# A change to a kernel

A Trainium2 kernel in raw Bass. Each change is traced through the code before it is run; then its result is given, and at the end why.

## The kernel

This version passes the check below. Parts that the changes do not touch are left out, as marked.

~~~python
from contextlib import ExitStack
import numpy as np
import concourse.bass as bass
from concourse import mybir
F32 = mybir.dt.float32
F32R = mybir.dt.float32r
BF16 = mybir.dt.bfloat16
U8 = mybir.dt.uint8
ALU = mybir.AluOpType
ACT = mybir.ActivationFunctionType
AX = mybir.AxisListType
P = 128
BATCH, SEQ, HID = 128, 64, 1024
# ... lines 14 to 16 left out
HEADS, HEAD = 8, 64
PART = HEADS * HEAD
HP = HEADS // 2
QKV = 3 * PART
# ... lines 21 to 29 left out
def live(t, steps=PAIRS):
    return not isinstance(t, int) or 0 <= t < steps
# ... lines 32 to 36 left out
def run_steps(eng, step, first, loop_from, loop_to, last):
    for s in range(first, loop_from):
        step(s // 2, s % 2)
    with eng.Fori(loop_from // 2, loop_to // 2) as r:
        step(r, 0)
        step(r, 1)
    for s in range(loop_to, last + 1):
        step(s // 2, s % 2)
def build(nc, x, cond, fside, w0, b0, w1, b1, w2, b2, experts, bias_k,
# ... lines 46 to 48 left out
    exp_d = nc.dram_tensor("exp_d", [PARTS, P, SEQ * SEQ // OG], BF16, kind="Internal").ap()
# ... lines 50 to 52 left out
    vals_d = nc.dram_tensor("vals_d", [PAIRS, P, HP * P], F32, kind="Internal").ap()
    x1_d = nc.dram_tensor("x1_d", [PAIRS, P, HID], F32, kind="Internal").ap()
    with ExitStack() as whole:
        def sb(name, shape, dt=F32):
            return whole.enter_context(nc.sbuf_tensor(name, shape, dt))
        ident = sb("ident", [P, P])
        with ExitStack() as setup:
            setup_tiles = setup_tensors(nc, setup)
        late = Late()
        late.wo_rows = sb("wo_rows", [P, PH, PART])
        late.kernel_u8 = sb("kernel_u8", [P, PH, HID], U8)
        late.conv_rows = sb("conv_rows", [SEQ, GC, TAPS])
        late.bo = sb("bo_sb", [P, HID])
        late.scale = sb("scale_sb", [P, 1])
        late.conv_pad = sb("conv_pad", [SEQ, CK, GC])
        late.conv = sb("conv", [P, PH, BG, GC])
        with ExitStack() as weights:
            w_hi = weights.enter_context(nc.sbuf_tensor("w_hi", [P, HC, QKV], F32R))
            w_lo = weights.enter_context(nc.sbuf_tensor("w_lo", [P, HC, QKV], F32R))
        late.wo_hi = sb("wo_hi", [P, HP, HID], F32R)
        late.wo_lo = sb("wo_lo", [P, HP, HID], F32R)
        late.bands = sb("bands", [P, 2, GROUPS, P])
        late.vals = sb("vals_in", [P, 2, HP, P])
        late.x_sb = sb("x_res", [P, 2, HID])
        attend(nc, x_rows, cond, fside, w0, b0, w1, b1, w2, b2, experts, bias_k, ctx_w, w_qkv, b_qkv,
               w_o, b_o, conv_w, ffn_k, ffn_scale, ident, setup_tiles, late, w_hi, w_lo, exp_d, mix_d, aggb_d, convb_d, vals_d)
        feed_forward(nc, x_rows, ident, late, convb_d, vals_d, x1_d, out_rows)
class Late:
    pass
class Setup:
    pass
# ... lines 84 to 92 stand in the diff
MIXES = SEQ * SEQ // BANK
def setup_tensors(nc, stack):
    def sb(name, shape, dt=F32):
        return stack.enter_context(nc.sbuf_tensor(name, shape, dt))
    s = Setup()
    s.tri = sb("tri", [P, P])
    s.cond = sb("cond_sb", [BATCH, P])
    s.w0 = sb("w0_sb", [P, P])
    s.w1 = sb("w1_sb", [P, P])
    s.w2 = sb("w2_sb", [P, EXPERTS])
    s.b0 = sb("b0_sb", [P, 1])
    s.b1 = sb("b1_sb", [P, 1])
    s.b2 = sb("b2_sb", [BATCH, EXPERTS])
    s.bias_k = sb("bk_sb", [EXPERTS, SEQ])
# ... lines 107 to 113 stand in the diff
    s.cond_t = sb("cond_t", [P, BATCH])
    s.ctxw_t = sb("ctxw_t", [P, SEQ])
    s.h1 = sb("h1", [P, BATCH])
    s.h2 = sb("h2", [P, BATCH])
    s.logits = sb("logits", [BATCH, EXPERTS])
    s.neg_max = sb("neg_max", [BATCH, 1])
    s.att_sum = sb("att_sum", [BATCH, 1])
    s.att_inv = sb("att_inv", [BATCH, 1])
    s.att_e = sb("att_e", [BATCH, EXPERTS])
    s.att = sb("att", [BATCH, EXPERTS])
    s.att_split = sb("att_split", [BATCH, 2, EXPERTS], BF16)
    s.att_rest = sb("att_rest", [BATCH, EXPERTS])
    s.att_parts = sb("att_parts", [BATCH, PARTS, PARTS, EXPERTS])
    s.att_t = sb("att_t", [EXPERTS, BATCH])
    s.att_parts_t = sb("att_parts_t", [KS, BATCH], BF16)
    s.aggb = sb("aggb", [BATCH, SEQ])
    s.convb = sb("convb", [BATCH, SEQ])
    s.mix = sb("mix", [BATCH, MIX_SLOTS, BANK])
    return s
def attend(nc, x_rows, cond, fside, w0, b0, w1, b1, w2, b2, experts, bias_k, ctx_w, w_qkv, b_qkv,
           w_o, b_o, conv_w, ffn_k, ffn_scale, ident, st, late, w_hi, w_lo, exp_d, mix_d, aggb_d, convb_d, vals_d):
    with ExitStack() as ctx:
        def sb(name, shape, dt=F32):
            return ctx.enter_context(nc.sbuf_tensor(name, shape, dt))
        def bank(name):
            return ctx.enter_context(nc.psum_tensor(name, [P, BANK], F32))
        def sem(name):
            return ctx.enter_context(nc.semaphore(name))
        sb("weights_rest", [P, 2 * HC * QKV - (2 * HP * HID + 2 * GROUPS * P + 2 * HP * P + 2 * HID)])
        mask = sb("mask", [P, SEQ])
        masked = sb("masked", [P, SEQ])
        qk_bias = sb("qk_bias", [P, 2 * HP])
        v_bias = sb("v_bias", [P, PART])
# ... lines 147 to 152 left out
        v_sb = sb("v_sb", [P, 2, PART])
        qk_t = sb("qk_t", [P, 2 * HP, 2 * P])
        scores = sb("scores", [P, HEADS, SEQ])
        row_max = sb("row_max", [P, HEADS])
        exps = sb("exps", [P, HEADS, SEQ])
# ... lines 158 to 160 left out
        probs_t = sb("probs_t", [P, HEADS, P])
        vals = sb("vals", [P, 2, HP, P])
# ... lines 163 to 165 left out
        vals_ps = [bank("vals_ps0"), bank("vals_ps1")]
        inputs_in = [sem("inputs_in0"), sem("inputs_in1")]
        bias_in, cleared = sem("bias_in"), sem("cleared")
        y_acc, y_added, y_high, y_low = sem("y_acc"), sem("y_added"), sem("y_high"), sem("y_low")
        qkv_acc, qkv_out = sem("qkv_acc"), sem("qkv_out")
        scores_acc, scores_cut, scores_masked = sem("scores_acc"), sem("scores_cut"), sem("scores_masked")
        maxed, shifted, exped, summed, inverted = (sem("maxed"), sem("shifted"), sem("exped"), sem("summed"),
                                                   sem("inverted"))
        probs_ready, probs_turned, probs_t_out = sem("probs_ready"), sem("probs_turned"), sem("probs_t_out")
        vals_acc, vals_out = sem("vals_acc"), sem("vals_out")
        vals_stored = [sem("vals_stored0"), sem("vals_stored1")]
        FIRST, LOOP, ENDS, LAST = -1, 2, QUADS - 2, QUADS
        cond_in, w0_in, w1_in, w2_in, biases_in, experts_in = (sem("cond_in"), sem("w0_in"), sem("w1_in"), sem("w2_in"),
                                                               sem("biases_in"), sem("experts_in"))
        experts_split, parts_stored, parts_in = sem("experts_split"), sem("parts_stored"), sem("parts_in")
        rows_in = [sem(f"rows_in{n}") for n in range(WB)]
        zeroed, consts, masks = sem("zeroed"), sem("consts"), sem("masks")
        chain_pe, chain_act, chain_dve = sem("chain_pe"), sem("chain_act"), sem("chain_dve")
        mix_acc, mix_out = sem("mix_acc"), [sem("mix_out0"), sem("mix_out1")]
        mix_stored = [sem(f"mix_stored{n}") for n in range(MIX_SLOTS)]
        biases_stored, late_in = sem("biases_stored"), sem("late_in")
        attn_first = sem("attn_first")
        wo_turned, wo_high, wo_low = sem("wo_turned"), sem("wo_high"), sem("wo_low")
        pad_zero, padded = sem("pad_zero"), sem("padded")
        bands_turned, bands_out = sem("bands_turned"), sem("bands_out")
        wo_ps = qkv_ps
        wt_acc, wt_hi, wt_lo = sem("wt_acc"), sem("wt_hi"), sem("wt_lo")
# ... lines 193 to 209 stand in the diff
            f, half = n // 2, n % 2
            return w[:, 4 * half:4 * half + 4, f * P:(f + 1) * P]
        with nc.Block() as block:
            @block.sync
            def _(sp):
                def load_first_attention():
                    sp.wait_ge(qkv_acc, 6 * QUADS)
                    for n in range(2):
                        sp.wait_ge(vals_stored[n], 16)
                        sp.dma_start(late.vals[:, n, :, :].rearrange("p a n -> p (a n)"), vals_d[n]).then_inc(attn_first, 16)
                        sp.dma_start(late.x_sb[:, n, :], x_rows[n]).then_inc(attn_first, 16)
                def load_tile(f):
                    if f >= WB:
                        sp.wait_ge(wt_acc, 2 * (f - WB + 1))
                    sp.dma_start(w_rows[f % WB], w_qkv[f * P:(f + 1) * P, :]).then_inc(rows_in[f % WB], 16)
                def load_small(*loads):
                    for dst, src, done in loads:
                        sp.dma_start(dst, src).then_inc(done, 16)
                def store_mixed(n):
                    sp.wait_ge(mix_out[n % 2], n // 2 + 1)
                    sp.dma_start(mix_d.rearrange("b i o -> b (i o)")[:, n * BANK:(n + 1) * BANK],
                                 st.mix[:, n % MIX_SLOTS, :]).then_inc(mix_stored[n % MIX_SLOTS], 16)
                def load_late():
                    sp.wait_ge(wt_acc, 2 * FT)
                    for dst, src in ((late.wo_rows[:, :, :], w_o.rearrange("(j p) n -> j p n", p=PH)),
                                     (late.kernel_u8[:, :, :], ffn_k.rearrange("(j p) f -> j p f", p=PH)),
# ... lines 236 to 239 left out
                def load_x(t, r, c):
                    if live(t - 2):
                        sp.wait_ge(y_added, 2 * (t - 1))
                    sp.dma_start(x_sb[:, c, :], x_rows[t]).then_inc(inputs_in[c], 16)
# ... lines 244 to 248 left out
                def store(t, r, c):
                    sp.wait_ge(vals_out, t + 1)
                    sp.dma_start(vals_d[t], vals[:, c, :, :].rearrange("p a n -> p (a n)")).then_inc(vals_stored[c], 16)
                def step(r, c):
                    q = at(r, c, 0)[0]
                    for e in range(2):
                        if live(q + 2, QUADS):
                            load_x(*pair(q + 2, e))
                            load_mix(*pair(q + 2, e))
                        if live(q - 1, QUADS):
                            store(*pair(q - 1, e))
                        if isinstance(q, int) and q == QUADS and e == 0:
                            load_first_attention()
                    if isinstance(q, int) and q == 0:
                        load_late()
                mix_pairs = mix_d.rearrange("(t b) i o -> t (b i) o", b=2)
                load_small((st.cond[:, :], cond, cond_in),
                           (st.experts[:, :], experts.rearrange("k (g o) i a -> (k g) (o i a)", g=OG), experts_in),
                           (st.w0[:, :], w0, w0_in),
                           (st.b0[:, :], b0.rearrange("(p a) -> p a", a=1), w0_in))
                load_tile(0)
                load_small((st.w1[:, :], w1, w1_in),
                           (st.b1[:, :], b1.rearrange("(p a) -> p a", a=1), w1_in),
                           (st.w2[:, :], w2, w2_in),
                           (st.b2[:, :], b2.rearrange("(a k) -> a k", a=1).to_broadcast([BATCH, EXPERTS]), w2_in))
                load_tile(1)
                for part in range(PARTS):
                    sp.wait_ge(experts_split, (1, 3, 4)[part])
                    sp.dma_start(exp_d[part], st.exp_split[:, part, :]).then_inc(parts_stored, 16)
                load_small((st.ctx_w[:, :], ctx_w, biases_in),
                           (st.bias_k[:, :], bias_k, biases_in),
                           (st.fside[:, :], fside.rearrange("(a k) -> a k", a=1).to_broadcast([BATCH, SEQ]), biases_in))
                load_tile(2)
                sp.wait_ge(parts_stored, 16 * PARTS)
                for part in range(PARTS):
                    sp.dma_start(st.exp_parts[part * KS // PARTS:(part + 1) * KS // PARTS, :, :].rearrange("k o i -> k (o i)"),
                                 exp_d.rearrange("h (k g) x -> (h k) (g x)", g=OG)).then_inc(parts_in, 16)
                for f in range(3, 8):
                    load_tile(f)
                for n in range(MIXES):
                    store_mixed(n)
                    if n == 3:
                        load_x(0, 0, 0)
                    if n == 5:
# ... lines 293 to 298 stand in the diff
                for n in range(MIX_SLOTS):
# ... lines 300 to 306 stand in the diff
                             for n in range(2 * HP)],
                           (v_bias[:, :], b_qkv[2 * PART:].rearrange("(a n) -> a n", a=1).to_broadcast([P, PART]), bias_in))
                run_steps(sp, step, FIRST, LOOP, ENDS, LAST)
                sp.wait_ge(late_in, 80)
                sp.wait_ge(attn_first, 64)
                for c in range(2):
                    sp.wait_ge(vals_stored[c], 16 * (PAIRS // 2))
            @block.gpsimd
            def _(pool):
                nc.gpsimd.memset(ident[:, :], 0.0).then_inc(zeroed, 1)
                nc.gpsimd.memset(st.tri[:, :], 1.0).then_inc(zeroed, 1)
                pool.wait_ge(zeroed, 2)
                nc.gpsimd.affine_select(out=ident[:, :], in_=ident[:, :], compare_op=ALU.not_equal, fill=1.0,
                                        base=0, pattern=[[-1, P]], channel_multiplier=1).then_inc(consts, 1)
                nc.gpsimd.affine_select(out=st.tri[:, :], in_=st.tri[:, :], compare_op=ALU.is_ge, fill=0.0,
                                        base=0, pattern=[[-1, P]], channel_multiplier=1).then_inc(consts, 1)
                nc.gpsimd.memset(mix_sb[:, 0, :], 0.0).then_inc(cleared, 1)
                nc.gpsimd.memset(mix_sb[:, 1, :], 0.0).then_inc(cleared, 1)
                nc.gpsimd.memset(probs[:, :, :], 0.0).then_inc(cleared, 1)
                def add_masked(t, r, c):
                    pool.wait_ge(scores_cut, t + 1)
                    nc.gpsimd.tensor_tensor(scores[:, :, :], scores[:, :, :],
                                            masked[:, :].unsqueeze(1).to_broadcast([P, HEADS, SEQ]),
                                            ALU.add).then_inc(scores_masked, 1)
                def low_part(t, r, c, slot):
                    for b in range(2):
                        chunks = slice(4 * b, 4 * b + 4)
# ... lines 334 to 337 left out
                def step(r, c):
                    q = at(r, c, 0)[0]
                    for e in range(2):
                        if live(q - 1, QUADS):
                            add_masked(*pair(q - 1, e))
                        if live(q + 1, QUADS):
                            low_part(*pair(q + 1, e), at(r, c, 1)[2])
                run_steps(pool, step, FIRST, LOOP, ENDS, LAST)
                nc.gpsimd.memset(late.conv_pad[:, :, :], 0.0).then_inc(pad_zero, 1)
            @block.scalar
            def _(act):
# ... lines 349 to 366 left out
                def tile_high(f):
                    for n in (2 * f, 2 * f + 1):
                        act.wait_ge(wt_acc, n + 1)
                        nc.scalar.activation(wt_out(w_hi, n), wt_ps[n % 4][:, :].rearrange("p (q f) -> p q f", q=4),
                                             ACT.Copy).then_inc(wt_hi, 1)
                def values_out(t, r, c):
# ... lines 373 to 375 left out
                    nc.scalar.activation(vals[:, c, :, :], vals_ps[c][:, :].rearrange("p (a n) -> p a n", a=HP),
                                         ACT.Copy).then_inc(vals_out, 1)
                def exponent(t, r, c):
                    act.wait_ge(shifted, t + 1)
                    if live(t - 1):
                        act.wait_ge(probs_ready, t)
                    nc.scalar.activation(exps[:, :, :], scores[:, :, :], ACT.Exp).then_inc(exped, 1)
                def high_part(t, r, c, slot):
                    if live(r - 2, QUADS):
                        act.wait_ge(qkv_acc, 6 * (r - 1))
                    for b in range(2):
                        chunks = slice(4 * b, 4 * b + 4)
                        act.wait_ge(y_added, 2 * t + b + 1)
                        nc.scalar.activation(y_hi[:, slot, chunks, c * P:(c + 1) * P], y_sum[:, chunks, :], ACT.Copy).then_inc(y_high, 1)
                def probs_turned_out(t, r, c):
                    if live(t - 1):
                        act.wait_ge(vals_acc, t)
                    for b in range(2):
                        act.wait_ge(probs_turned, 2 * t + b + 1)
                        nc.scalar.activation(probs_t[:, 4 * b:4 * b + 4, :],
                                             y_ps[b][:, :].rearrange("p (a n) -> p a n", a=4),
                                             ACT.Copy).then_inc(probs_t_out, 1)
                def wo_high_part(*phases):
                    for n in phases:
                        act.wait_ge(wo_turned, n + 1)
                        nc.scalar.activation(late.wo_hi[:, :, n * P:(n + 1) * P],
                                             wo_ps[n % 2][:, :].rearrange("p (a n) -> p a n", a=HP),
                                             ACT.Copy).then_inc(wo_high, 1)
# ... lines 404 to 409 stand in the diff
                        exponent(*pair(q - 1, 0))
                    if ending:
                        wo_high_part(2, 3)
                    if live(q + 1, QUADS):
                        high_part(*pair(q + 1, 0), at(r, c, 1)[2])
                    if live(q - 1, QUADS):
                        probs_turned_out(*pair(q - 1, 0))
                        exponent(*pair(q - 1, 1))
                        values_out(*pair(q - 1, 0))
                    if ending:
                        wo_high_part(4, 5)
                    if live(q + 1, QUADS):
                        high_part(*pair(q + 1, 1), at(r, c, 1)[2])
                    if live(q - 1, QUADS):
                        probs_turned_out(*pair(q - 1, 1))
                        values_out(*pair(q - 1, 1))
                    if ending:
                        wo_high_part(6, 7)
                run_setup(gate, tile_high, step)
                run_steps(act, step, 0, LOOP, ENDS, LAST)
                for d in range(2):
                    act.wait_ge(bands_turned, d + 1)
                    nc.scalar.activation(late.bands[:, d, :, :].rearrange("p g (q o) -> p q g o", q=PH),
                                         wo_ps[(PH + d) % 2][:, :].rearrange("p (q g o) -> p q g o", q=PH, g=GROUPS),
                                         ACT.Copy).then_inc(bands_out, 1)
            @block.vector
            def _(dve):
                dve.wait_ge(consts, 2)
                for b in range(2):
                    rows = slice(SEQ * b, SEQ * b + SEQ)
                    last = nc.vector.tensor_copy(mask[rows, :], st.tri[rows, rows])
                last.then_inc(masks, 1)
                dve.wait_ge(masks, 1)
                nc.vector.tensor_scalar(masked[:, :], mask[:, :], -MASKED, MASKED, ALU.mult, ALU.add).then_inc(masks, 1)
                def gate(k):
                    if k == 0:
                        dve.wait_ge(chain_pe, 1)
                        nc.vector.tensor_copy(st.cond_t[:, :], qkv_ps[0][:, 0:BATCH]).then_inc(chain_dve, 1)
# ... lines 448 to 459 stand in the diff
                        nc.vector.tensor_tensor(st.logits[:, :], qkv_ps[1][:, 0:EXPERTS], st.b2[:, :],
                                                ALU.add).then_inc(chain_dve, 1)
                        dve.wait_ge(chain_dve, 2)
                        nc.vector.tensor_reduce(st.neg_max[:, :], st.logits[:, :], AX.X, ALU.max,
                                                negate=True).then_inc(chain_dve, 1)
                        dve.wait_ge(chain_act, 3)
                        nc.vector.reciprocal(st.att_inv[:, :], st.att_sum[:, :]).then_inc(chain_dve, 1)
                        dve.wait_ge(chain_dve, 4)
                        nc.vector.tensor_scalar(st.att[:, :], st.att_e[:, :], st.att_inv[:, 0:1], None,
                                                ALU.mult).then_inc(chain_dve, 1)
                        dve.wait_ge(chain_dve, 5)
                        nc.vector.tensor_copy(st.att_split[:, 0, :], st.att[:, :]).then_inc(chain_dve, 1)
                        dve.wait_ge(chain_dve, 6)
                        nc.vector.tensor_tensor(st.att_rest[:, :], st.att[:, :], st.att_split[:, 0, :],
                                                ALU.subtract).then_inc(chain_dve, 1)
                        dve.wait_ge(chain_dve, 7)
                        nc.vector.tensor_copy(st.att_split[:, 1, :], st.att_rest[:, :]).then_inc(chain_dve, 1)
                        dve.wait_ge(chain_dve, 8)
                        for part in range(2):
                            nc.vector.tensor_copy(st.att_parts[:, part, :, :],
                                                  st.att_split[:, part, :].unsqueeze(1).to_broadcast([BATCH, PARTS, EXPERTS])
                                                  ).then_inc(chain_dve, 1)
                        nc.vector.tensor_tensor(st.att_parts[:, 2, :, :],
                                                st.att_rest[:, :].unsqueeze(1).to_broadcast([BATCH, PARTS, EXPERTS]),
                                                st.att_split[:, 1, :].unsqueeze(1).to_broadcast([BATCH, PARTS, EXPERTS]),
                                                ALU.subtract).then_inc(chain_dve, 1)
# ... lines 486 to 500 left out
                def tile_low(f):
                    for n in (2 * f, 2 * f + 1):
                        dve.wait_ge(wt_hi, n + 1)
                        nc.vector.tensor_tensor(wt_out(w_lo, n), wt_ps[n % 4][:, :].rearrange("p (q f) -> p q f", q=4),
                                                wt_out(w_hi, n).bitcast(F32), ALU.subtract).then_inc(wt_lo, 1)
                def qk_part_out(q, i):
                    if isinstance(q, int) and q == 0 and i == 0:
                        dve.wait_ge(bias_in, 16 * (2 * HP + 1))
# ... lines 509 to 511 left out
                    nc.vector.tensor_tensor(qk_t[:, 2 * i:2 * i + 2, :],
# ... lines 513 to 515 left out
                def v_out(t, q, e):
# ... lines 517 to 519 left out
                    nc.vector.tensor_tensor(v_sb[:, e, :], qkv_ps[e][:, :], v_bias[:, :], ALU.add).then_inc(qkv_out, 1)
                def wo_low_part(*phases):
                    for n in phases:
                        dve.wait_ge(wo_high, n + 1)
                        nc.vector.tensor_tensor(late.wo_lo[:, :, n * P:(n + 1) * P],
                                                wo_ps[n % 2][:, :].rearrange("p (a n) -> p a n", a=HP),
                                                late.wo_hi[:, :, n * P:(n + 1) * P].bitcast(F32),
                                                ALU.subtract).then_inc(wo_low, 1)
                def softmax(t, r, c):
                    ending = isinstance(t, int) and t >= PAIRS - 2
# ... lines 530 to 532 left out
                    for parity in range(2):
                        last = nc.vector.tensor_tensor(
                            scores[:, HP * parity:HP * parity + HP, :],
                            score_ps[parity][:, c * HP * SEQ:(c + 1) * HP * SEQ].rearrange("p (a f) -> p a f", a=HP),
                            mask[:, :].unsqueeze(1).to_broadcast([P, HP, SEQ]), ALU.mult)
# ... lines 538 to 546 left out
                    dve.wait_ge(exped, t + 1)
                    nc.vector.tensor_reduce(row_sum[:, :], exps[:, :, :], AX.X, ALU.add).then_inc(summed, 1)
                    dve.wait_ge(summed, t + 1)
                    nc.vector.reciprocal(row_inv[:, :], row_sum[:, :]).then_inc(inverted, 1)
                def normalise(t, r, c):
                    dve.wait_ge(inverted, t + 1)
                    if live(t - 1):
                        dve.wait_ge(probs_turned, 2 * t)
                    for b in range(2):
                        half = slice(SEQ * b, SEQ * b + SEQ)
                        for parity in range(2):
                            heads = slice(HP * parity, HP * parity + HP)
                            last = nc.vector.tensor_tensor(
                                probs[half, :, half].rearrange("p (a e) f -> p e a f", e=2)[:, parity],
                                exps[half, heads, :],
                                row_inv[half, heads].unsqueeze(2).to_broadcast([SEQ, HP, SEQ]), ALU.mult)
                    last.then_inc(probs_ready, 1)
                def add_bias(t, r, c):
                    for b in range(2):
                        chunks = slice(4 * b, 4 * b + 4)
                        dve.wait_ge(y_acc, 2 * t + b + 1)
                        if live(t - 1):
                            dve.wait_ge(y_low, 2 * t + b - 1)
                        nc.vector.tensor_tensor(y_sum[:, chunks, :], y_ps[b][:, :].rearrange("p (a n) -> p a n", a=4),
                                                aggb_sb[:, c, :].unsqueeze(1).to_broadcast([P, 4, P]),
                                                ALU.add).then_inc(y_added, 1)
                def step(r, c):
# ... lines 574 to 579 stand in the diff
                    if live(q, QUADS):
                        qk_part_out(q, 1)
                    if live(q + 1, QUADS):
                        add_bias(*pair(q + 1, 0))
                    if live(q - 1, QUADS):
                        softmax(*pair(q - 1, 1))
                    if live(q, QUADS):
                        qk_part_out(q, 2)
                    if live(q - 1, QUADS):
                        normalise(*pair(q - 1, 1))
                    if live(q, QUADS):
                        qk_part_out(q, 3)
                    if live(q + 1, QUADS):
                        add_bias(*pair(q + 1, 1))
                    if live(q, QUADS):
                        v_out(*pair(q, 0))
                        v_out(*pair(q, 1))
                run_setup(gate, tile_low, step)
                dve.wait_ge(cleared, 3)
                run_steps(dve, step, 0, LOOP, ENDS, LAST)
                dve.wait_ge(pad_zero, 1)
                dve.wait_ge(late_in, 80)
                nc.vector.tensor_copy(late.conv_pad[:, 7:7 + TAPS, :],
                                      late.conv_rows[:, :, :].rearrange("o i k -> o k i")).then_inc(padded, 1)
                wo_low_part(4, 5, 6, 7)
            @block.tensor
            def _(pe):
# ... lines 607 to 643 left out
                def turn_tile(f):
                    pe.wait_ge(rows_in[f % WB], 16 * (f // WB + 1))
                    for n in (2 * f, 2 * f + 1):
                        if n >= 4:
                            pe.wait_ge(wt_lo, n - 3)
                        for q in range(4):
                            h = 4 * (n % 2) + q
                            last = pe.transpose(wt_ps[n % 4][:, q * P:(q + 1) * P],
                                                w_rows[f % WB][:, h * P:(h + 1) * P], ident[:, :])
                        last.then_inc(wt_acc, 1)
                def mix_x(t, r, c):
                    if isinstance(t, int) and t == 0:
# ... lines 656 to 667 left out
                def bank_ready(q, i):
                    if isinstance(q, int) and q == 0:
                        pe.wait_ge(wt_lo, min(4 * (i + 1), 2 * FT) if i < 4 else 2 * FT)
                        pe.wait_ge(chain_dve, 16)
                    if not isinstance(q, int) or 6 * q + i >= 2:
# ... lines 673 to 686 left out
                def v_part(q, e, slot):
                    bank_ready(q, 4 + e)
                    n = 0
                    for h in range(HC):
                        for y, w in ((y_hi, w_hi), (y_hi, w_lo), (y_lo, w_hi)):
                            last = pe.matmul(qkv_ps[e][:, :], y[:, slot, h, e * P:(e + 1) * P], w[:, h, 2 * PART:3 * PART],
# ... lines 693 to 695 left out
                def score(t, r, c):
# ... lines 697 to 700 left out
                    for a in range(HP):
                        for b in range(2):
                            rows = slice(SEQ * b, SEQ * b + SEQ)
                            for parity in range(2):
                                head = slice(HEAD * parity, HEAD * parity + HEAD)
                                cols = slice(c * P + SEQ * b, c * P + SEQ * b + SEQ)
                                last = pe.matmul(score_ps[parity][rows, (c * HP + a) * SEQ:(c * HP + a + 1) * SEQ],
                                                 qk_t[head, a, cols], qk_t[head, HP + a, cols], start=True, stop=True)
                    last.then_inc(scores_acc, 1)
                def turn_probs(t, r, c):
                    pe.wait_ge(probs_ready, t + 1)
                    pe.wait_ge(y_added, min(2 * (t + 5), 2 * PAIRS) if isinstance(t, int) else 2 * (t + 5))
# ... lines 713 to 716 left out
                def values(t, r, c):
# ... lines 718 to 721 left out
                    for a in range(HP):
                        for parity in range(2):
                            head = 2 * a + parity
                            last = pe.matmul(vals_ps[c][HEAD * parity:HEAD * parity + HEAD, a * P:(a + 1) * P],
                                             v_sb[:, c, head * HEAD:(head + 1) * HEAD], probs_t[:, head, :],
                                             start=True, stop=True)
                    last.then_inc(vals_acc, 1)
                def turn_wo(*phases):
                    for n in phases:
                        if n == 0:
                            pe.wait_ge(late_in, 80)
                            pe.wait_ge(qkv_out, 6 * QUADS)
                        if n >= 2:
                            pe.wait_ge(wo_low, n - 1)
                        for a in range(HP):
                            last = pe.transpose(wo_ps[n % 2][:, a * P:(a + 1) * P], late.wo_rows[:, n, a * P:(a + 1) * P],
                                                ident[:, :])
                        last.then_inc(wo_turned, 1)
                def turn_bands():
                    pe.wait_ge(padded, 1)
                    for d in range(2):
                        pe.wait_ge(wo_low, PH + d - 1)
                        for q in range(PH):
                            first = 7 + PH * d - q
                            last = pe.transpose(wo_ps[(PH + d) % 2][:, q * SEQ:(q + 1) * SEQ],
                                                late.conv_pad[:, first:first + PH, :].rearrange("o k i -> o (k i)"),
                                                ident[0:SEQ, 0:SEQ])
                        last.then_inc(bands_turned, 1)
                def step(r, c):
# ... lines 751 to 756 stand in the diff
                    if isinstance(q, int) and q == QUADS:
                        turn_wo(0, 1, 2, 3)
                    if live(q, QUADS):
                        qk_part(q, 1, slot)
                    if live(q + 1, QUADS):
                        mix_x(*pair(q + 1, 0))
                    if live(q, QUADS):
                        qk_part(q, 2, slot)
                    if live(q - 1, QUADS):
                        turn_probs(*pair(q - 1, 0))
                    if live(q, QUADS):
                        qk_part(q, 3, slot)
                    if live(q - 1, QUADS):
                        values(*pair(q - 1, 0))
                    if isinstance(q, int) and q == QUADS:
                        turn_wo(4, 5)
                    if live(q + 1, QUADS):
                        mix_x(*pair(q + 1, 1))
                    if live(q, QUADS):
                        v_part(q, 0, slot)
                    if live(q - 1, QUADS):
                        turn_probs(*pair(q - 1, 1))
                    if live(q, QUADS):
                        v_part(q, 1, slot)
                    if live(q - 1, QUADS):
                        values(*pair(q - 1, 1))
                run_setup(gate, turn_tile, step)
                run_steps(pe, step, 0, LOOP, ENDS, LAST)
                turn_wo(6, 7)
                turn_bands()
def feed_forward(nc, x_rows, ident, late, convb_d, vals_d, x1_d, out_rows):
    with ExitStack() as ctx:
        def sb(name, shape, dt=F32):
            return ctx.enter_context(nc.sbuf_tensor(name, shape, dt))
# ... lines 791 to 794 left out
        wo_hi, wo_lo, bands, vals, x_sb = late.wo_hi, late.wo_lo, late.bands, late.vals, late.x_sb
# ... lines 796 to 800 left out
        vals_hi = sb("vals_hi", [P, 2, HP, P], F32R)
        vals_lo = sb("vals_lo", [P, 2, HP, P], F32R)
# ... lines 803 to 823 left out
        with nc.Block() as block:
            @block.sync
            def _(sp):
                def load_attention(t, r, c):
                    sp.wait_ge(x1_ready, 2 * (t - 1))
                    sp.dma_start(vals[:, c, :, :].rearrange("p a n -> p (a n)"), vals_d[t]).then_inc(attn_in[c], 16)
# ... lines 830 to 852 left out
                def step(r, c):
                    if live(at(r, c, 2)[0]):
                        store_x1(*at(r, c, 2))
                    if live(at(r, c, 2)[0]) and live(at(r, c, 4)[0]):
                        load_attention(*at(r, c, 4))
                    if live(at(r, c, 2)[0]):
                        load_window(*at(r, c, 2))
                    if live(at(r, c, 1)[0]):
                        load_x1(*at(r, c, 1))
                    if live(at(r, c, 0)[0]):
                        store_result(*at(r, c, 0))
                sp.wait_ge(edges, 4)
                run_steps(sp, step, FIRST, LOOP, ENDS, LAST)
# ... lines 866 to 868 left out
            def _(pool):
# ... lines 870 to 883 left out
                def step(r, c):
                    if live(at(r, c, 1)[0]):
                        conv_low_part(*at(r, c, 1))
                run_steps(pool, step, FIRST, LOOP, ENDS, LAST)
            @block.scalar
            def _(act):
# ... lines 890 to 896 left out
                def values_high_part(t, r, c):
# ... lines 898 to 900 left out
                    nc.scalar.activation(vals_hi[:, c], vals[:, c], ACT.Copy).then_inc(vals_high, 1)
                def step(r, c):
                    if live(at(r, c, 1)[0]):
                        conv_high_part(*at(r, c, 1))
                    if live(at(r, c, 3)[0]):
                        values_high_part(*at(r, c, 3))
                run_steps(act, step, FIRST, LOOP, ENDS, LAST)
            @block.vector
            def _(dve):
                def values_low_part(t, r, c):
                    dve.wait_ge(vals_high, t + 1)
                    nc.vector.tensor_tensor(vals_lo[:, c], vals[:, c], vals_hi[:, c].bitcast(F32),
# ... lines 913 to 947 left out
                def step(r, c):
                    if live(at(r, c, 2)[0]):
                        add_x(*at(r, c, 2))
                    if live(at(r, c, 1)[0]):
                        add_conv_bias(*at(r, c, 1))
                    if live(at(r, c, 3)[0]):
                        values_low_part(*at(r, c, 3))
                    if live(at(r, c, 0)[0]):
                        finish(*at(r, c, 0))
                run_steps(dve, step, FIRST, LOOP, ENDS, LAST)
            @block.tensor
            def _(pe):
                def project(t, r, c):
                    pe.wait_ge(vals_low, t + 1)
                    for b in range(2):
# ... lines 963 to 965 left out
                        for a in range(HP):
                            for v, w in ((vals_hi, wo_hi), (vals_hi, wo_lo), (vals_lo, wo_hi)):
                                last = pe.matmul(out_ps[b][:, :], v[:, c, a, :], w[:, a, b * BANK:(b + 1) * BANK],
                                                 start=(n == 0), stop=(n == 3 * HP - 1))
# ... lines 970 to 982 left out
                def feed(t, r, c):
                    if isinstance(t, int) and t == 0:
# ... lines 985 to 996 left out
                def step(r, c):
                    if live(at(r, c, 2)[0]):
                        project(*at(r, c, 2))
                    if live(at(r, c, 1)[0]):
                        convolve(*at(r, c, 1))
                    if live(at(r, c, 0)[0]):
                        feed(*at(r, c, 0))
                run_steps(pe, step, FIRST, LOOP, ENDS, LAST)
# ... lines 1005 to 1024 left out
~~~

## The check

Each version is built for the chip and then run in the instruction-level simulator with its race detector on. The run must end, and the outputs must be finite and agree with the reference within bounds. A version can fail by a data race, a semaphore race, a deadlock, NaN or inf, wrong values, a read of memory that it has not written, or a refusal by the build. The simulator fills memory that was never written with NaN and refuses most reads of bytes that still belong to an earlier tile.

## Change 1, to the kernel above

~~~diff
--- before.py
+++ after.py
@@ -84,9 +84,9 @@
 CK = 24
 FT = QKV // P
 WB = 7
-OWN = 1
+OWN = 2
 MIX_SLOTS = 4
-EARLY = 7
+QT = 2 * PART // P
 PARTS = 3
 KS = PARTS * PARTS * EXPERTS
 OG = P // EXPERTS
@@ -107,7 +107,6 @@
     s.ctx_w = sb("ctxw_sb", [SEQ, P])
     s.fside = sb("fside_sb", [BATCH, SEQ])
     s.experts = sb("exp_w", [P, SEQ * SEQ // OG])
-    s.exp_rest = sb("exp_rest", [P, SEQ * SEQ // OG])
     s.exp_split = sb("exp_split", [P, PARTS, SEQ * SEQ // OG], BF16)
     s.exp_parts = sb("exp_parts", [KS, SEQ, SEQ], BF16)
     s.w_rows = sb("w_rows", [P, OWN, HID])
@@ -193,17 +192,16 @@
         wt_ps = score_ps + vals_ps
         mix_ps = [y_ps[0], y_ps[1]]
         w_rows = [st.w_rows[:, n, :] for n in range(OWN)] + [
-            probs_t[:, :, :].rearrange("p a n -> p (a n)"), qk_t[:, 0:HP, :].rearrange("p a n -> p (a n)"),
-            qk_t[:, HP:2 * HP, :].rearrange("p a n -> p (a n)"),
-            v_sb[:, :, :].rearrange("p a n -> p (a n)"), vals[:, :, :, :].rearrange("p s a n -> p (s a n)"),
+            probs_t[:, :, :].rearrange("p a n -> p (a n)"), v_sb[:, :, :].rearrange("p a n -> p (a n)"),
+            vals[:, :, :, :].rearrange("p s a n -> p (s a n)"), qk_t[:, 0:HP, :].rearrange("p a n -> p (a n)"),
             y_sum[:, :, :].rearrange("p a n -> p (a n)")]
+        exp_rest = exps[:, :, :].rearrange("p a n -> p (a n)")[:, 0:SEQ * SEQ // OG]
         def run_setup(gate, tile, step):
             gate(0)
-            for f in range(FT):
+            for f in range(QT):
                 gate(f + 1)
                 tile(f)
-                if f == EARLY:
-                    step(-1, 1)
+            step(-1, 1)
         def mixes_at(k):
             return range(4 * (k - 5), 4 * (k - 5) + 4) if k in (5, 6) else ()
         def wt_out(w, n):
@@ -293,6 +291,7 @@
                         sp.wait_ge(chain_dve, 16)
                         sp.dma_start(aggb_d.rearrange("t a (b o) -> (t a b) o", b=2), st.aggb[:, :]).then_inc(biases_stored, 16)
                         sp.dma_start(convb_d.rearrange("t a (b o) -> (t a b) o", b=2), st.convb[:, :]).then_inc(biases_stored, 16)
+                load_x(1, 0, 1)
                 load_tile(8)
                 sp.wait_ge(cleared, 3)
                 sp.wait_ge(biases_stored, 32)
@@ -300,7 +299,6 @@
                     sp.wait_ge(mix_stored[n], 16 * (MIXES // MIX_SLOTS))
                 load_mix(0, 0, 0)
                 load_mix(1, 0, 1)
-                load_x(1, 0, 1)
                 for f in range(9, FT):
                     load_tile(f)
                 load_small(*[(qk_bias[:, n:n + 1], b_qkv[n * P:(n + 1) * P].rearrange("(p a) -> p a", a=1), bias_in)
@@ -404,6 +402,9 @@
                 def step(r, c):
                     q = at(r, c, 0)[0]
                     ending = isinstance(q, int) and q == QUADS
+                    if isinstance(q, int) and q == 0:
+                        for f in range(QT, FT):
+                            tile_high(f)
                     if ending:
                         wo_high_part(0, 1)
                     if live(q - 1, QUADS):
@@ -448,12 +449,12 @@
                         dve.wait_ge(experts_in, 16)
                         nc.vector.tensor_copy(st.exp_split[:, 0, :], st.experts[:, :]).then_inc(experts_split, 1)
                         dve.wait_ge(experts_split, 1)
-                        nc.vector.tensor_tensor(st.exp_rest[:, :], st.experts[:, :], st.exp_split[:, 0, :],
+                        nc.vector.tensor_tensor(exp_rest, st.experts[:, :], st.exp_split[:, 0, :],
                                                 ALU.subtract).then_inc(experts_split, 1)
                         dve.wait_ge(experts_split, 2)
-                        nc.vector.tensor_copy(st.exp_split[:, 1, :], st.exp_rest[:, :]).then_inc(experts_split, 1)
+                        nc.vector.tensor_copy(st.exp_split[:, 1, :], exp_rest).then_inc(experts_split, 1)
                         dve.wait_ge(experts_split, 3)
-                        nc.vector.tensor_tensor(st.exp_split[:, 2, :], st.exp_rest[:, :], st.exp_split[:, 1, :],
+                        nc.vector.tensor_tensor(st.exp_split[:, 2, :], exp_rest, st.exp_split[:, 1, :],
                                                 ALU.subtract).then_inc(experts_split, 1)
                     if k == 3:
                         dve.wait_ge(chain_pe, 4)
@@ -574,6 +575,9 @@
                     q = at(r, c, 0)[0]
                     if live(q, QUADS):
                         qk_part_out(q, 0)
+                    if isinstance(q, int) and q == 0:
+                        for f in range(QT, FT):
+                            tile_low(f)
                     if live(q - 1, QUADS):
                         softmax(*pair(q - 1, 0))
                         normalise(*pair(q - 1, 0))
@@ -751,6 +755,9 @@
                     q, _, slot = at(r, c, 0)
                     if live(q, QUADS):
                         qk_part(q, 0, slot)
+                    if isinstance(q, int) and q == 0:
+                        for f in range(QT, FT):
+                            turn_tile(f)
                     if live(q - 1, QUADS):
                         score(*pair(q - 1, 0))
                         score(*pair(q - 1, 1))
~~~

### Trace

1. Hunks in order.
 - Constants: `OWN` goes from 1 to 2, `EARLY` goes, and `QT = 2 * PART // P` = 1024 // 128 = 8. `FT` = 1536 // 128 = 12.
 - `s.exp_rest` leaves the setup tiles.
 - `w_rows` is reordered: two own slots, then `probs_t`, `v_sb`, `vals`, `qk_t[:, 0:HP]`, `y_sum`. `exp_rest` becomes a view of `exps`. `run_setup` runs tiles 0..7, then `step(-1, 1)`.
 - Sync: `load_x(1, 0, 1)` moves ahead of `load_tile(8)`.
 - ACT, DVE and PE: each `step` runs tiles 8..11 when q == 0, touching `wt_ps`, `w_hi`, `w_lo`, `wt_acc`, `wt_hi` and `wt_lo`.
 - DVE `gate(0)` uses the new `exp_rest`.

2. Slots. The list holds 2 + 5 = 7 entries and `WB = 7`. Tiles 0..6 go to own0, own1, probs_t, v_sb, vals, qk_t low, y_sum. Tiles 7..11 go to own0, own1, probs_t, v_sb, vals. Each view has 1024 fp32: probs_t 8×128, v_sb 2×512, vals 2×4×128, qk_t 4×256. The shapes match `w_qkv[f * P:(f + 1) * P, :]`.

3. Does a reload overwrite a tile not yet turned? `sp.wait_ge(wt_acc, 2 * (f - WB + 1))` gives 2 for tile 7, 4 for tile 8, 6, 8 and 10 for tiles 9, 10 and 11. Tile 8 replaces tile 1, whose two increments bring `wt_acc` to 4; tile 11 replaces tile 4, done at 10. The row semaphores agree: tile 8 waits `rows_in[1]` ≥ 32. Each slot gets at most two loads, the second issued only after the first was consumed.

4. Space and aliasing of the setup tiles. They are released before `late` is allocated, so they lie under it. If they grew past it, `mix` (last) would lie under `w_hi`, which ACT writes from tile 0. `EXPERTS` and some geometry constants are left out. With `KS = 9 * EXPERTS` no more than 128 and 8 experts, `OG` = 16.
 - Setup in bytes: tri, cond, w0, w1 2048; w2, b0, b1, b2 72; bias_k, ctx_w, fside 1024; experts 1024; exp_split 1536; exp_parts 8192; w_rows 8192; cond_t, ctxw_t, h1, h2 1792; the logits-to-att_parts group 460; att_t, att_parts_t, aggb, convb 1280; mix 8192. The sum is 33812.
 - Late, with `PH` = 8, `GC` = 16 and `BG` = 8 inferred from the shapes: wo_rows 16384, kernel_u8 8192, bo 4096, scale 4, conv_pad 1536, conv 4096, which is 34308, plus 64 bytes per tap.
 The setup tiles stay inside, with a few hundred bytes to spare even before the taps. Dropping `exp_rest` supplies 1024 of the 4096 bytes added. The inferred constants leave some doubt.

5. `exp_rest` in `exps`. `exps` has 8 × 64 = 512 columns; the view needs 4096 // 16 = 256. DVE writes it, increments `experts_split` to 2, and waits for 2 before reading. The third operation waits for 3. A wait is needed here, since the Trainium skill's VectorE page says the drain does not make a same-engine read-after-write safe, and the waits are present. No `w_rows` slot uses `exps`. Its next printed writer is `exponent`, first in step 1, behind `shifted`, which follows the DVE work. Hidden lines might still name `st.exp_rest`; no printed line does.

6. Gates. `run_setup` once called gates 0..12 and now calls 0..8. Could a gate above 8 have carried work? `mixes_at` uses only 5 and 6. The bias results end at `chain_dve` 16, on which sync waits before `biases_stored` and the first `load_mix`. In the passing order DVE's `step(-1, 1)` ran after tile 7, that is after gate 8, and its `add_bias` uses `aggb_sb` and `y_acc`, which need those loads. Chain work behind gate 8 would have stalled that version, so gates 9..12 carried none of it.

7. `load_x(1, 0, 1)` earlier. t - 2 = -1 is not live, so it does not wait, and its destination is `x_sb[:, 1, :]`. It adds 16 to `inputs_in[1]` before `load_mix(1, 0, 1)` uses that slot. No printed setup line uses that half; the definition of `x_sb` is left out. The load is now issued ahead of `load_tile(8)`, of sync's waits before `load_mix(0, 0, 0)`, and of the two mix loads.

8. Step 0 for deadlock. PE does `qk_part(0, 0)` first; `bank_ready` asks `wt_lo` ≥ 4 and `chain_dve` ≥ 16, both supplied by setup. Then tile 8: n = 16 waits `wt_lo` ≥ 13, and n = 19 waits ≥ 16, all from tiles 0..7. n = 20 waits ≥ 17, from DVE's first deferred `tile_low`. DVE must first pass `qk_part_out(0, 0)`, with `bias_in` ≥ 144 and the first accumulation. PE has issued that accumulation before tile 8. Sync issues the nine bias loads after tiles 9..11, whose waits 6, 8 and 10 were met in setup. ACT starts step 0 with `tile_high(8..11)`, waiting `wt_acc` 17 to 24. At n = 23 PE waits `wt_lo` ≥ 20, after tile 9. There is no cycle.

9. Later in step 0. `qk_part(0, 3)` needs `wt_lo` ≥ 16, already met; `v_part` uses `2 * FT` = 24, now met by the deferred tiles, which PE has issued ahead of it. Sync in step 0 loads t = 4 and t = 5, needing `y_added` 6 and 8 from `mix_x(2)` and `mix_x(3)`; then `load_late` waits `wt_acc` ≥ 24. PE needs neither t = 4 nor the late data within step 0.

10. Does a step 0 result overwrite rows not yet turned? `qk_part_out(0, 0)` writes `qk_t[:, 0:2, :]`, part of slot 5. Slot 5 held only tile 5, turned before `qk_part(0, 0)`, and the tensor engine page says MATMULs complete in program order, so the `qkv_acc` wait covers it. Tile 12 does not exist. `v_sb` holds tile 10 until `v_out`, which follows `v_part` and so `wt_lo` 24. `probs_t` (tile 9) and `vals` (tile 11) are first written by ACT in step 1, after ACT itself waited `wt_acc` 24. `y_sum` held only tile 6, before `step(-1, 1)`.

11. PSUM banks. `wt_ps` is `score_ps + vals_ps`, four banks taken by n % 4; `qk_part` and `mix_x` use `qkv_ps` and `y_ps`. The same bank passes PE → ACT by `wt_acc`, ACT → DVE by `wt_hi`, DVE → PE by `wt_lo` ≥ n - 3, so the collision that the PSUM page warns of has no opening. Scores start in step 1, after `v_part` waited for `wt_lo` 24.

12. Weights. Tiles 8..11 write columns 1024..1535 of `w_hi` and `w_lo`; the qk parts read columns below 1024 by the tile waits, and v reads the rest after 24. The column sets are disjoint.

13. Late loads over setup. `wt_acc` 24 covers own slots with tiles 7 and 8; `mix` and bias stores were waited on by sync itself. `q == 0` as an int occurs once per engine, since `LOOP = 2` keeps step 0 outside `Fori`.

14. No fault was found. The riskiest new access is `qk_part_out(0, 0)` writing `qk_t` while tiles 8..11 are still loading; moving `qk_t[:, 0:HP]` to slot 5 with `WB = 7` closes it, since no second tile lands there. Residual doubt is the setup size against `late` and the hidden lines. The forecast is a pass.

Verdict before the run: it passes the check (chance of passing: 87 in 100).

### Result

The version passed the check.

## Why change 1 passed

A near version read memory that it had not written, or went out of bounds:

~~~text
RuntimeError: Attempt to read data for sbuf tensor w_hi (id: 48) accessed memory that's potentially conflicting with
  - mix (line 96, 
~~~

From that version to this one:

~~~diff
--- before.py
+++ after.py
@@ -108,5 +108,4 @@
     s.fside = sb("fside_sb", [BATCH, SEQ])
     s.experts = sb("exp_w", [P, SEQ * SEQ // OG])
-    s.exp_rest = sb("exp_rest", [P, SEQ * SEQ // OG])
     s.exp_split = sb("exp_split", [P, PARTS, SEQ * SEQ // OG], BF16)
     s.exp_parts = sb("exp_parts", [KS, SEQ, SEQ], BF16)
@@ -197,4 +196,5 @@
             vals[:, :, :, :].rearrange("p s a n -> p (s a n)"), qk_t[:, 0:HP, :].rearrange("p a n -> p (a n)"),
             y_sum[:, :, :].rearrange("p a n -> p (a n)")]
+        exp_rest = exps[:, :, :].rearrange("p a n -> p (a n)")[:, 0:SEQ * SEQ // OG]
         def run_setup(gate, tile, step):
             gate(0)
@@ -450,10 +450,10 @@
                         nc.vector.tensor_copy(st.exp_split[:, 0, :], st.experts[:, :]).then_inc(experts_split, 1)
                         dve.wait_ge(experts_split, 1)
-                        nc.vector.tensor_tensor(st.exp_rest[:, :], st.experts[:, :], st.exp_split[:, 0, :],
+                        nc.vector.tensor_tensor(exp_rest, st.experts[:, :], st.exp_split[:, 0, :],
                                                 ALU.subtract).then_inc(experts_split, 1)
                         dve.wait_ge(experts_split, 2)
-                        nc.vector.tensor_copy(st.exp_split[:, 1, :], st.exp_rest[:, :]).then_inc(experts_split, 1)
+                        nc.vector.tensor_copy(st.exp_split[:, 1, :], exp_rest).then_inc(experts_split, 1)
                         dve.wait_ge(experts_split, 3)
-                        nc.vector.tensor_tensor(st.exp_split[:, 2, :], st.exp_rest[:, :], st.exp_split[:, 1, :],
+                        nc.vector.tensor_tensor(st.exp_split[:, 2, :], exp_rest, st.exp_split[:, 1, :],
                                                 ALU.subtract).then_inc(experts_split, 1)
                     if k == 3:
~~~

The tightest place is SBUF space. The setup tiles are released before `late` is allocated, so the two share addresses, and `mix`, the last setup tile, must end before `w_hi` begins. `OWN = 2` adds 4096 bytes per partition to `w_rows`. Deleting `s.exp_rest` gives 1024 back.

With 8 experts and `PH`, `GC` and `BG` as 8, 16 and 8 (inferred), the setup sizes sum to 33812 bytes. The sizes of the `late` tiles ahead of `w_hi` sum to 34308 plus 64 per tap.

The near version kept `exp_rest`, making the setup sum 34836, more than the 34308 counted before the taps. `TAPS` is not printed. Its message names exactly this pair: a read of `w_hi` conflicting with `mix`. The rule, from the message and the stated check, is that the simulator refuses most reads of bytes still belonging to an earlier tile.

The replacement view, `exps[:, :, :].rearrange("p a n -> p (a n)")[:, 0:SEQ * SEQ // OG]`, needs 256 of 512 columns. Its write and reads are separated by `dve.wait_ge(experts_split, 2)` and `(experts_split, 3)`. `exps` is not in `w_rows`, and `exponent` first writes it in step 1.

On a chip. No chip run of this version is shown, and a pass in the simulator leaves that open.

The trace in hindsight. The forecast was right. Step 4 decided it: the recount gives the same 33812 and 34308, 496 bytes apart, and it named `mix` under `w_hi` as the danger, the pair in the near version's message. Step 5 closed the cost of the cure. 

Step 4 rests on inferred constants and an unprinted `TAPS`. Step 6 infers the contents of gates whose bodies are left out, and step 7 depends on the unprinted definition of `x_sb`. The pass settles the fit of setup under `late`, and that no hidden line still needs `st.exp_rest`, in the simulator. Step 14 called the `qk_t` write the riskiest; the known failure lay in the space of step 4.

To carry over. When a change grows temporary tiles that later tensors overlay, add both sides in bytes up to the first tensor written while the temporaries still live. If a temporary is moved into another tensor to make room, check that tensor's other writers and the waits between the write and its reads.
